# A change to a kernel

A Trainium2 kernel in Tile. Each change is traced through the code before it is run; then its result is given, and at the end why.

## The inputs

The reference program's inputs, by name, type and shape:

~~~text
L0_attn_x_seq: float32 [4, 1024, 128]
L0_attn_Wq: float32 [128, 128]
L0_attn_bq: float32 [128]
L0_attn_Wk: float32 [128, 128]
L0_attn_bk: float32 [128]
L0_attn_Wv: float32 [128, 128]
L0_attn_bv: float32 [128]
L0_attn_gamma: float32 []
L0_ffn_w_router: float32 [8, 128]
L0_ffn_w1: float32 [8, 128, 176]
L0_ffn_w2: float32 [8, 176, 128]
L0_ffn_w3: float32 [8, 128, 176]
L0_c: float32 [4, 128]
L0_wmod: float32 [128, 768]
L1_attn_Wq: float32 [4, 128, 128]
L1_attn_bq: float32 [4, 128]
L1_attn_Wk: float32 [4, 128, 128]
L1_attn_bk: float32 [4, 128]
L1_attn_Wv: float32 [4, 128, 128]
L1_attn_bv: float32 [4, 128]
L1_attn_Wo: float32 [4, 128, 128]
L1_attn_bo: float32 [4, 128]
L1_attn_W1: float32 [4, 128, 512]
L1_attn_b1: float32 [4, 512]
L1_attn_W2: float32 [4, 512, 128]
L1_attn_b2: float32 [4, 128]
L1_attn_g1: float32 [4, 128]
L1_attn_be1: float32 [4, 128]
L1_attn_g2: float32 [4, 128]
L1_attn_be2: float32 [4, 128]
L1_attn_gf: float32 [128]
L1_attn_bef: float32 [128]
L1_ffn_Wr: float32 [128, 8]
L1_ffn_br: float32 [8]
L1_ffn_W1: float32 [8, 128, 256]
L1_ffn_b1: float32 [8, 256]
L1_ffn_W2: float32 [8, 256, 128]
L1_ffn_b2: float32 [8, 128]
L1_c: float32 [4, 128]
L1_wmod: float32 [128, 768]
L2_attn_W_write: float32 [128, 128]
L2_attn_W_read: float32 [128, 128]
L2_attn_W_beta: float32 [1, 128]
L2_attn_decay: float32 [1]
L2_ffn_Wr: float32 [128, 8]
L2_ffn_br: float32 [8]
L2_ffn_W1: float32 [8, 128, 512]
L2_ffn_b1: float32 [8, 512]
L2_ffn_W2: float32 [8, 512, 128]
L2_ffn_b2: float32 [8, 128]
L2_c: float32 [4, 128]
L2_wmod: float32 [128, 768]
L3_attn_Wq: float32 [128, 128]
L3_attn_bq: float32 [128]
L3_attn_Wk: float32 [128, 128]
L3_attn_bk: float32 [128]
L3_attn_Wv: float32 [128, 128]
L3_attn_bv: float32 [128]
L3_attn_Wa: float32 [1, 128]
L3_attn_ba: float32 [1]
L3_attn_Wb: float32 [1, 128]
L3_attn_bb: float32 [1]
L3_attn_Wg: float32 [128, 128]
L3_attn_bg: float32 [128]
L3_attn_Wo: float32 [128, 128]
L3_attn_bo: float32 [128]
L3_ffn_Wp1: float32 [128, 128]
L3_ffn_bp1: float32 [128]
L3_ffn_Wp2: float32 [128, 8]
L3_ffn_bp2: float32 [8]
L3_ffn_W1: float32 [8, 128, 256]
L3_ffn_b1: float32 [8, 256]
L3_ffn_W2: float32 [8, 256, 128]
L3_ffn_b2: float32 [8, 128]
L3_ffn_Wo: float32 [128, 128]
L3_ffn_bo: float32 [128]
L3_c: float32 [4, 128]
L3_wmod: float32 [128, 768]
~~~

## The kernel

This version passes the check below. Parts that the changes do not touch are left out, as marked.

~~~python
from contextlib import ExitStack
import numpy as np
import concourse.bass as bass
import concourse.tile as tile
from concourse import mybir
from concourse._compat import with_exitstack
F32 = mybir.dt.float32
I32 = mybir.dt.int32
AF = mybir.ActivationFunctionType
ALU = mybir.AluOpType
AX = mybir.AxisListType
P = 128
B = 4
T = 1024
NS = T // P
NT = B * T
NC = NT // 512
NTL = NT // P
E = 8
L0H = 176
L0J = E * L0H // P
L1L = 4
ROUTE, LAST, EXPERT = 30, 52, 40
GATES = 4
BIG = 3.0e38
def _layout(spec):
    at, n = {}, 0
    for name, width in spec:
        at[name] = (n, n + width)
        n += width
    return at, n
_CONST, _CONST_N = _layout(
    [("ident", P), ("rank8", E), ("iota8", E), ("pidx", 1), ("p1", 1), ("n128", 1),
     ("mu", P), ("hm", 4), ("hsel", 16), ("bm", P), ("e_ji", P), ("e_ij", P), ("row1", P), ("lvl", 7 * P)]
)
_COLS_SPEC = [(f"c{i}", B) for i in range(4)] + [("l0_bq", 1), ("l0_bk", 1)]
for _i in range(L1L):
    _COLS_SPEC += [(f"l1_{n}{_i}", 1) for n in ("bq", "bk", "bo", "b2", "g1", "be1", "g2", "be2")]
    _COLS_SPEC += [(f"l1_b1{_i}", 4)]
_COLS_SPEC += [("l1_gf", 1), ("l1_bef", 1), ("l1f_b1", 2 * E)]
_COLS_SPEC += [(f"l3_{n}", 1) for n in ("bq", "bk", "bg", "bo", "fbp1", "fbo")]
_COLS, _COLS_N = _layout(_COLS_SPEC)
_ROWS, _ROWS_N = _layout(
    [("l0_gamma", 1), ("l0_bk", P), ("l0_bv", P), ("l1_bv", L1L * P), ("l1f_br", E), ("l2_decay", 1),
     ("l2f_br", E), ("l3_bv", P), ("l3_bab", 2), ("l3f_bp2", E)]
)
_W0, _W0_N = _layout(
    [("wq", P), ("wk", P), ("wkv", 2 * P), ("wr", E), ("w1", E * L0H), ("w3", E * L0H), ("w2", L0J * P),
     ("sel", E * L0H)]
)
_W1, _W1_N = _layout(
    [("wq", L1L * P), ("wk", L1L * P), ("wv", L1L * P), ("wo", L1L * P), ("w1", L1L * 4 * P),
     ("w2", L1L * 4 * P), ("wr", E), ("fw1", E * 2 * P), ("fw2", E * 2 * P), ("fb2", P)]
)
_W2, _W2_N = _layout([("wwrite", P), ("wbeta", 1), ("wread", P), ("wr", E)])
_W3, _W3_N = _layout(
    [("wq", P), ("wk", P), ("wv", P), ("wab", 2), ("wg", P), ("wo", P), ("wp1", P), ("wp2", E), ("fwo", P)]
)
G2_N = 512 + 512 + 4 + 1
G3_N = 256 + 256 + 2 + 1
def _constants():
    i = np.arange(P)
    out = np.zeros((P, _CONST_N), np.float32)
    def put(name, a):
        lo, hi = _CONST[name]
        out[:, lo:hi] = np.asarray(a, np.float32).reshape(P, hi - lo)
    row, col = i[:, None], i[None, :]
    put("ident", row == col)
    put("mu", row <= col)
    lvl = []
    for k in range(7):
        s = 1 << k
        lvl.append((row // (2 * s) == col // (2 * s)) & ((row // s) % 2 == 1) & ((col // s) % 2 == 0))
    put("lvl", np.stack(lvl, 1))
    put("e_ji", np.maximum(col - row, 0))
    put("e_ij", np.maximum(row - col, 0))
    put("row1", np.broadcast_to(col + 1, (P, P)))
    put("n128", np.full(P, P))
    put("p1", i + 1)
    put("pidx", i)
    put("iota8", np.broadcast_to(np.arange(E), (P, E)))
# ... lines 82 to 89 left out
class Flow:
# ... lines 91 to 94 left out
    def __init__(self):
        self.clock = dict.fromkeys(("PE", "DVE", "ACT", "POOL", "SP"), 0.0)
        self.free, self.marks, self.table = {}, {}, None
# ... lines 98 to 103 left out
    def mark(self, key, later=0.0):
        self.marks[key] = self.at + later
    def _start(self, chain):
# ... lines 107 to 116 left out
        if what == "wait":
            return max(chain["t"], self.marks[arg]) if arg in self.marks else None
# ... lines 119 to 123 left out
    def run(self, chains):
        live = [{"gen": g, "t": 0.0, "want": None, "rank": 0.0, "no": i} for i, g in enumerate(chains)]
        while live:
# ... lines 127 to 137 left out
            first = min(s for s, _ in ready)
            at, c = next((s, c) for s, c in ready if s <= first + self.SLACK)
# ... lines 140 to 168 left out
def run(table=None, **engines):
    return ("run", (table, engines))
# ... lines 171 to 175 left out
def rank(r):
    return ("rank", r)
def spawn(chain):
    return ("spawn", chain)
def wait(key):
    return ("wait", key)
# ... lines 182 to 193 left out
def adaln_stack_kernel(ctx: ExitStack, tc: tile.TileContext, a):
# ... lines 195 to 198 left out
    lnp = ctx.enter_context(tc.tile_pool(name="norm", bufs=2))
# ... lines 200 to 238 left out
    first = _CONST["rank8"][0], _ROWS["l1_bv"][0]
    nc.scalar.dma_start(cols, a["cols"])
    nc.sync.dma_start(cst[:, : first[0]], a["consts"][:, : first[0]])
    nc.scalar.dma_start(rows[:, : first[1]], a["rows"][: first[1]].partition_broadcast(P))
# ... lines 243 to 262 left out
    x4, h4 = steps(x), steps(h)
    def chunk(t, c):
        return t[:, c * 512 : (c + 1) * 512]
    def load_x(lo, hi):
        nc.sync.dma_start(x4[:, :, lo:hi, :], steps(a["x"])[:, :, lo:hi, :])
# ... lines 268 to 286 left out
    mods = [cp.tile([P, 6, B], F32, name=f"mod{i}") for i in range(4)]
# ... lines 288 to 306 left out
    with tc.tile_pool(name="modp", bufs=1) as mp:
# ... lines 308 to 310 left out
        nc.scalar.dma_start(cst[:, first[0] :], a["consts"][:, first[0] :])
# ... lines 312 to 315 left out
        nc.scalar.dma_start(rows[:, first[1] :], a["rows"][first[1] :].partition_broadcast(P))
# ... lines 317 to 330 left out
    def layernorm(src, dst, affine):
# ... lines 332 to 345 left out
        if len(affine) == 1:
            S.activation(dst, v4(xn), AF.Identity, scale=affine[0][0], bias=affine[0][1])
        else:
            for t in range(4):
                S.activation(
                    dst[:, t, :], xn[:, t * P : (t + 1) * P], AF.Identity, scale=affine[t][0], bias=affine[t][1]
                )
    def mod_col(i, k, b):
        return mods[i][:, k, b : b + 1]
    def ln_step(i, n):
        layernorm(x4[:, :, n, :], h4[:, :, n, :], [(mod_col(i, 1, b), mod_col(i, 0, b)) for b in range(B)])
    def ln_chunk(i, c):
        b = c // 2
        layernorm(v4(chunk(x, c)), v4(chunk(h, c)), [(mod_col(i, 4, b), mod_col(i, 3, b))])
    def add_gated_step(i, n, val):
        for b in range(B):
            V.scalar_tensor_tensor(x4[:, b, n, :], val[:, b, :], mod_col(i, 2, b), x4[:, b, n, :], ALU.mult, ALU.add)
    def add_gated_chunk(i, c, val):
        V.scalar_tensor_tensor(chunk(x, c), val, mod_col(i, 5, c // 2), chunk(x, c), ALU.mult, ALU.add)
# ... lines 365 to 371 left out
    def stock(fl, kind, n, shape=(P, B, P), dt=F32):
# ... lines 373 to 379 left out
    def norm(fl, src, dst, affine):
        xb = yield from one("xt")
        pb = yield from one("ps")
        p = v4(pb.t)
        yield run(PE=4 * TR_LEN)
        for t in range(4):
            PE.transpose(p[:, t, :], src[:, t, :], ident)
        xt = xb.t
        yield run(ACT=COPY_LEN)
        S.copy(xt, p)
        fl.give(pb)
        st, mv = (yield from one("st")), (yield from one("mv"))
        ve, rs = (yield from one("ve")), (yield from one("rs"))
        yield run(DVE=1.74)
        for t in range(4):
            V.bn_stats(st.t[:, t, :], xt[:, t, :])
        for t in range(4):
            V.bn_aggr(mv.t[:, t, :], st.t[:, t, :])
        yield run(POOL=1.3)
        G.tensor_scalar(ve.t, mv.t[:, :, 1], 1e-5, None, ALU.add)
        G.tensor_tensor(rs.t, ve.t, mhalf, ALU.pow)
        yield run(DVE=4 * STT_LEN)
        for t in range(4):
            V.tensor_scalar(
                xt[:, t, :], xt[:, t, :], mv.t[:, t, 0:1], rs.t[:, t : t + 1], ALU.subtract, ALU.mult
            )
        fl.give(st, mv, ve, rs)
        pb = yield from one("ps")
        p = v4(pb.t)
        yield run(PE=4 * TR_LEN)
        for t in range(4):
            PE.transpose(p[:, t, :], xt[:, t, :], ident)
        fl.give(xb)
        if len(affine) == 1:
            yield run(ACT=0.78)
            S.activation(dst, p, AF.Identity, scale=affine[0][0], bias=affine[0][1])
        else:
            yield run(ACT=2.28)
            for t in range(4):
                S.activation(dst[:, t, :], p[:, t, :], AF.Identity, scale=affine[t][0], bias=affine[t][1])
        fl.give(pb)
# ... lines 421 to 427 left out
    def route_stock(fl, n_gd=3, n_gt=2):
# ... lines 429 to 438 left out
    def route(fl, n, wr, bias):
# ... lines 440 to 444 left out
        yield run(PE=0.8)
        for b in range(B):
            mm(lg[:, b, :], h4[:, b, n, :], wr)
        yield run(DVE=0.5)
# ... lines 449 to 479 left out
        yield run(PE=4 * TR_LEN)
# ... lines 481 to 483 left out
        yield run(ACT=COPY_LEN)
        S.copy(flat(gt.t)[:E, :], pb.t[:E, :])
        fl.give(pb)
        yield run(SP=0.2)
        nc.sync.dma_start(gd.t, flat(gt.t)[:E, :])
        fl.mark(("gates", n), 2.5)
        return gt, gd
    def l0():
        pw_rows = [once(f"pw{i}", (P, P // 2 + P)) for i in range(2)]
        g2, grow = small("pw_g", (P, 8)), once("pw_row", (P, P))
        dec, g128 = pw_rows[1][:, P // 2 :], g2[:, 7:8]
        dw = dec[:, P - 1 : P]
        fl = flow()
        psum = banks()
        fl.stock("ps", psum[:7])
        fl.stock("po", psum[7:])
        norm_stock(fl, 3)
        route_stock(fl)
        fl.stock("o", [v4(norm_tile(tag)) for tag in ("ln_xc", "ln_sq", "ln_xn")])
        for kind, n in (("q", 2), ("k", 1), ("kd", 2), ("at", 2), ("qs", 2)):
            stock(fl, kind, n)
        stock(fl, "va", 2, (P, B, P + 1))
        stock(fl, "s", 2, (P, B, P + 1))
        stock(fl, "rd", 2, (P, 2))
        stock(fl, "fu", 4, (P, 512))
        stock(fl, "gate", 12, (P, 512))
        stock(fl, "wm", 1, (P, 6 * P))
        for b in fl.free["va"]:
            G.memset(b.t[:, :, P : P + 1], 1.0)
        ready, states, routed, gates, pos = {}, {-1: None}, {}, {}, {}
        def powers():
            half_p = P // 2
            yield rank(-1.5)
            V.tensor_copy(g2[:, 0:1], R("l0_gamma"))
            yield run(DVE=7 * 0.1)
            for k in range(1, 8):
                V.tensor_tensor(g2[:, k : k + 1], g2[:, k - 1 : k], g2[:, k - 1 : k], ALU.mult)
            for t in pw_rows:
                G.memset(t[:, :half_p], 0.0)
            G.tensor_copy(pw_rows[0][:, half_p:], ident)
            for k in range(7):
                src, dst, s = pw_rows[k % 2], pw_rows[1 - k % 2], 1 << k
                yield run(DVE=0.35)
                V.scalar_tensor_tensor(
                    dst[:, half_p:], src[:, half_p - s : half_p - s + P], g2[:, k : k + 1], src[:, half_p:],
                    ALU.mult, ALU.add,
                )
            fl.mark("dec")
            V.tensor_copy(grow[:, 0:1], g2[:, 0:1])
            for k in range(7):
                s = 1 << k
                yield run(DVE=0.16)
                V.tensor_scalar(grow[:, s : 2 * s], grow[:, :s], g2[:, k : k + 1], None, ALU.mult)
            fl.mark("grow")
        def affine(k):
            return [(mod_col(0, k + 1, b), mod_col(0, k, b)) for b in range(B)]
        def modulations():
            yield wait(("po", 3))
            for i in range(1, 4):
                yield rank(NS + i)
                wm = yield from one("wm")
                yield run(SP=0.2)
                nc.sync.dma_start(wm.t, a[f"wmod{i}"])
                fl.mark(("wm", i), 12.0)
                yield wait(("wm", i))
                pb = yield from one("ps")
                yield run("silu", PE=6 * 0.22, DVE=3.0, ACT=0.3)
                modulate(i, wm.t, pb.t[:, : 6 * B].rearrange("p (k b) -> p k b", b=B))
                fl.give(wm, pb)
        def prep(w):
            for n in range(w, NS, 2):
                yield rank(n - 2)
                yield from norm(fl, x4[:, :, n, :], h4[:, :, n, :], affine(0))
                yield from prep_step(n)
        def prep_step(n):
            hn = h4[:, :, n, :]
            qb, kb = (yield from one("q")), (yield from one("k"))
            for o, nm in ((qb, "q"), (kb, "k")):
                pb = yield from one("ps")
                yield run(PE=mm_len(512))
                mm(v4(pb.t), W(0, "w" + nm), hn)
                yield run(ACT=act_len(512))
                S.activation(o.t, v4(pb.t), AF.Relu, bias=C("l0_b" + nm))
                fl.give(pb)
            yield wait("dec")
            va, kd = (yield from one("va")), (yield from one("kd"))
            pv, pk = yield take("ps", 2)
            yield run(PE=4 * mm_len(P) + 4 * TR_LEN)
            for b in range(B):
                mm(v4(pv.t)[:, b, :], h4[:, b, n, :], W(0, "wkv", 1))
            for b in range(B):
                PE.transpose(v4(pk.t)[:, b, :], kb.t[:, b, :], ident)
            yield run(DVE=dve_len(512), ACT=act_len(512))
            V.tensor_tensor(va.t[:, :, :P], v4(pv.t), rep(R("l0_bv"), B), ALU.add)
            S.activation(kd.t, v4(pk.t), AF.Copy, scale=dw)
            fl.give(pv, pk)
            at = yield from one("at")
            pb = yield from one("ps")
            yield run(PE=4 * mm_len(P))
            for b in range(B):
                mm(v4(pb.t)[:, b, :], kb.t[:, b, :], qb.t[:, b, :])
            yield run(DVE=dve_len(512))
            V.tensor_tensor(at.t, v4(pb.t), rep(dec, B), ALU.mult)
            fl.give(pb, kb)
            qs = None
            if n:
                yield wait("grow")
                qs = yield from one("qs")
                yield run(POOL=pool_len(512))
                G.tensor_tensor(qs.t, qb.t, rep(grow, B), ALU.mult)
            fl.give(qb)
            ready[n] = va, kd, at, qs
            fl.mark(("prep", n))
        def halves_of(pbs):
            return [pb.t[:, : 2 * (P + 1)].rearrange("p (a b) -> p a b", a=2) for pb in pbs]
        def state():
            for n in range(NS - 1):
                yield rank(n - 2)
                yield wait(("prep", n))
                va, kd, _, _ = ready[n]
                s = yield from one("s")
                pbs = yield take("ps", 2)
                yield run(PE=4 * mm_len(P + 1))
                for b in range(B):
                    mm(halves_of(pbs)[b // 2][:, b % 2, :], kd.t[:, b, :], va.t[:, b, :])
                yield run(DVE=2 * dve_len(2 * P + 2))
                for i, p in enumerate(halves_of(pbs)):
                    b2 = slice(2 * i, 2 * i + 2)
                    if n:
                        V.scalar_tensor_tensor(s.t[:, b2, :], states[n - 1].t[:, b2, :], g128, p, ALU.mult, ALU.add)
                    else:
                        V.tensor_copy(s.t[:, b2, :], p)
                fl.give(*pbs)
                states[n] = s
                fl.mark(("s", n))
        def attn():
            for n in range(NS):
                yield rank(n - 1)
                yield wait(("prep", n))
                va, kd, at, qs = ready.pop(n)
                if n:
                    yield wait(("s", n - 1))
                s = states[n - 1]
                o = yield from one("o")
                pbs = yield take("ps", 2)
                yield run(PE=(1.79 if n else 0.9))
                for b in range(B):
                    p = halves_of(pbs)[b // 2][:, b % 2, :]
                    mm(p, at.t[:, b, :], va.t[:, b, :], True, n == 0)
                    if n:
                        mm(p, qs.t[:, b, :], s.t[:, b, :], False, True)
                rds = yield take("rd", 2)
                yield run(DVE=0.7)
                for rd, p in zip(rds, halves_of(pbs)):
                    V.tensor_scalar(rd.t, p[:, :, P], 1e-6, None, ALU.add)
                    V.reciprocal(rd.t, rd.t)
                yield run(ACT=4 * 0.39)
                for b in range(B):
                    p = halves_of(pbs)[b // 2][:, b % 2, :P]
                    S.activation(o.t[:, b, :], p, AF.Copy, scale=rds[b // 2].t[:, b % 2 : b % 2 + 1])
                fl.give(*pbs, *rds, at)
                if n:
                    fl.give(qs)
                if n < NS - 1:
                    yield wait(("s", n))
                fl.give(va, kd)
                if n:
                    fl.give(s)
                pb = yield from one("ps")
                yield run(PE=4 * TR_LEN)
                for b in range(B):
                    PE.transpose(v4(pb.t)[:, b, :], o.t[:, b, :], ident)
                fl.give(o)
                yield run(DVE=4 * STT_LEN)
                add_gated_step(0, n, v4(pb.t))
                fl.give(pb)
                fl.mark(("x", n))
        def router():
            for n in range(NS):
                yield rank(n)
                yield wait(("x", n))
                yield from norm(fl, x4[:, :, n, :], h4[:, :, n, :], affine(3))
                gt, gd = yield from route(fl, n, W(0, "wr"), None)
                fl.give(gt)
                routed[n] = gd
                fl.mark(("routed", n))
        def gate_loads():
            for n in range(NS):
                yield rank(n)
                yield wait(("gates", n))
                yield wait(("routed", n))
                gd = routed.pop(n)
                for j in range(L0J):
                    g = yield from one("gate")
                    lo = j * P
                    cuts = [lo] + [e * L0H for e in range(E + 1) if lo < e * L0H < lo + P] + [lo + P]
                    yield run(SP=0.2 * len(cuts))
                    for c0, c1 in zip(cuts, cuts[1:]):
                        e = c0 // L0H
                        nc.sync.dma_start(g.t[c0 - lo : c1 - lo, :], gd.t[e, :].partition_broadcast(c1 - c0))
                    gates[n, j] = g
                    fl.mark(("gate", n, j), 3.0)
                fl.give(gd)
        def experts(w, ways):
            for i in range(w, NS * L0J, ways):
                n, j = divmod(i, L0J)
                yield rank(n + 4 + j / L0J)
                yield wait(("gate", n, j))
                hn = h4[:, :, n, :]
                u = yield from one("fu")
                pa, pb = yield take("ps", 2)
                yield run(PE=2 * mm_len(512))
                mm(v4(pa.t), W(0, "w1", j), hn)
                mm(v4(pb.t), W(0, "w3", j), hn)
                yield run("silu", ACT=act_len(512))
                S.activation(u.t, pa.t, AF.Silu)
                yield run(DVE=dve_len(512))
                V.tensor_tensor(u.t, u.t, pb.t, ALU.mult)
                fl.give(pa, pb)
                g = gates.pop((n, j))
                yield run(POOL=pool_len(512))
                G.tensor_tensor(u.t, u.t, g.t, ALU.mult)
                fl.give(g)
                if n not in pos:
                    pos[n] = None
                    pos[n] = [(yield from one("po")), 0]
                    fl.mark(("po", n))
                yield wait(("po", n))
                yield run(PE=mm_len(512))
                po, k = pos[n]
                mm(po.t, W(0, "w2", j), u.t, k == 0, k == L0J - 1)
                pos[n][1] += 1
                fl.give(u)
                if k == L0J - 1:
                    yield run(DVE=4 * STT_LEN)
                    for b in range(B):
                        V.scalar_tensor_tensor(
# ... lines 721 to 728 stand in the diff
                        ("y1", 2), ("fu", 5)):
            stock(fl, kind, n)
        stock(fl, "fe", 1, (P, 2, B, P))
        stock(fl, "a3", 2, (P, 3, B, P))
        three = new(wide, [P, 3 * 512], "three", bufs=1)
        fl.stock("ps", [ps() for _ in range(3)])
        fl.stock("acc", [acc()])
        fl.stock("sp", [[three[:, 512 * i : 512 * i + 512] for i in range(3)] + [acc()]])
        norm_stock(fl, 3)
        fl.stock("az", [v4(norm_tile(tag)) for tag in ("ln_xc", "ln_sq", "ln_xn")])
        stock(fl, "qx", 2, (P, 4, B, P))
        stock(fl, "vz", 2, (P, B, 544))
        stock(fl, "ard", 2, (P, B, 16))
        for b in fl.free["vz"]:
# ... lines 743 to 753 stand in the diff
                    yield rank(l * NS + n + ahead)
                    yield wait(("y", l, n))
                    yield from prep_step(l, n)
        def prep_step(l, n):
            yn = y4[:, :, n, :]
            qb, kb = (yield from one("aq")), (yield from one("ak"))
            eb = yield from one("fe")
            es = [eb.t[:, i] for i in range(2)]
            for e, o, nm in zip(es, (qb, kb), "qk"):
                pb = yield from one("ps")
                yield run(PE=mm_len(512))
                mm(v4(pb.t), W(1, "w" + nm, l), yn)
                yield run(DVE=dve_len(512), ACT=act_len(512))
                V.tensor_scalar(flat(e), pb.t, C(f"l1_b{nm}{l}"), 0.0, ALU.add, ALU.min)
                S.activation(flat(o.t), pb.t, AF.Relu, bias=C(f"l1_b{nm}{l}"))
                fl.give(pb)
            vb = yield from one("av")
            vp = yield from one("ps")
            yield run(PE=4 * mm_len(P))
            for b in range(B):
                mm(v4(vp.t)[:, b, :], y4[:, b, n, :], W(1, "wv", l))
            yield run("exp", ACT=1.1)
            both = eb.t.rearrange("p i b t -> p (i b t)")
            S.activation(both, both, AF.Exp)
            yield run(POOL=2 * pool_len(512))
            for e, o in zip(es, (qb, kb)):
                G.tensor_tensor(o.t, o.t, e, ALU.add)
            fl.give(eb)
            q, k = qb.t, kb.t
            lo = _ROWS["l1_bv"][0] + l * P
            yield run(DVE=dve_len(512))
            V.tensor_tensor(vb.t, v4(vp.t), rep(rows[:, lo : lo + P], B), ALU.add)
            fl.give(vp)
            kt = yield from one("akt")
            kp = yield from one("ps")
            yield run(PE=4 * TR_LEN)
            for b in range(B):
                PE.transpose(v4(kp.t)[:, b, :], k[:, b, :], ident)
            yield run(ACT=COPY_LEN)
            S.copy(kt.t, v4(kp.t))
            fl.give(kp)
            if n or l:
                yield wait(("ks", l, n - 1) if n else ("ks", l - 1, NS - 1))
            qc = yield from one("tmp")
            cb = yield from one("ps")
            cum = v4(cb.t)
            yield run(PE=4 * mm_len(P))
            for b in range(B):
                mm(cum[:, b, :], kt.t[:, b, :], mu)
            if n:
                yield run(DVE=4 * STT_LEN + 0.15)
                for b in range(B):
                    V.scalar_tensor_tensor(
# ... lines 807 to 902 left out
        def state():
            for l, n in every:
                yield rank(l * NS + n)
                yield wait(("aprep", l, n))
                _, _, kt, vb, _, _, _ = ready[l, n]
                if n < NS - 1:
                    if n:
                        t = yield from one("tmp")
                    kp = yield from one("ps")
                    yield run(PE=4 * mm_len(P))
                    for b in range(B):
                        mm(v4(kp.t)[:, b, :], kt.t[:, b, :], vb.t[:, b, :])
                    if n:
                        yield run(DVE=dve_len(512))
                        V.tensor_tensor(t.t, v4(kp.t), rep(K("bm"), B), ALU.mult)
                        fl.give(kp)
                        yield wait(("inter", l, n))
                        yield run(POOL=pool_len(512))
                        G.tensor_tensor(kv, kv, t.t, ALU.add)
                        fl.give(t)
                    else:
                        if l:
                            yield wait(("inter", l - 1, NS - 1))
                        yield run(DVE=dve_len(512))
                        V.tensor_tensor(kv, v4(kp.t), rep(K("bm"), B), ALU.mult)
                        fl.give(kp)
                fl.give(kt, vb)
                fl.mark(("kv", l, n))
        def values():
            for l, n in every:
# ... lines 933 to 936 left out
                if n:
                    yield wait(("kv", l, n - 1))
                    q = ready[l, n][0].t
                    yield run(PE=4 * mm_len(P))
                    for b in range(B):
                        PE.matmul(
                            num[:, b, :], kv[:, b, :], q[:, b, :], start=b == 0, stop=False, skip_group_check=True
# ... lines 944 to 962 left out
        def attn_out():
            for l, n in every:
                yield rank(l * NS + n)
                yield wait(("num", l, n))
                nb = nums.pop((l, n))
                qb, kb, kt, vb, rb, qx, vz = ready.pop((l, n))
                at = yield from one("tmp")
                yield run(DVE=dve_len(512))
                V.tensor_tensor(at.t, v4(nb.t), rb.t, ALU.mult)
                fl.give(nb, qb, kb, rb, qx, vz)
                z = yield from one("az")
                pb = yield from one("ps")
                yield run(PE=mm_len(512))
                mm(v4(pb.t), W(1, "wo", l), at.t)
                fl.give(at)
                yield run(DVE=dve_len(512))
                V.scalar_tensor_tensor(z.t, v4(pb.t), C(f"l1_bo{l}"), y4[:, :, n, :], ALU.add, ALU.add)
                fl.give(pb)
                ready["z", l, n] = z
                fl.mark(("z", l, n))
        def tail(which):
            for l in range(L1L):
                for n in range(which, NS, 2):
                    yield rank(l * NS + n + behind)
                    yield wait(("z", l, n))
                    yield from tail_step(l, n, ready.pop(("z", l, n)))
        def tail_step(l, n, z):
            y1 = yield from one("y1")
            yield from norm(fl, z.t, y1.t, [(C(f"l1_g1{l}"), C(f"l1_be1{l}"))])
            fl.give(z)
            us = []
            for f in range(4):
                u = yield from one("fu")
                pb = yield from one("ps")
                yield run(PE=mm_len(512))
                mm(pb.t, W(1, "w1", 4 * l + f), flat(y1.t))
                yield run("gelu", ACT=act_len(512))
                S.activation(flat(u.t), pb.t, AF.Gelu, bias=C(f"l1_b1{l}", f))
                fl.give(pb)
                us.append(u)
            po = yield from one("ps")
            for f in range(4):
                yield run(PE=mm_len(512))
                mm(po.t, W(1, "w2", 4 * l + f), flat(us[f].t), f == 0, f == 3)
                fl.give(us[f])
            yield run(DVE=dve_len(512))
            V.scalar_tensor_tensor(flat(y1.t), po.t, C(f"l1_b2{l}"), flat(y1.t), ALU.add, ALU.add)
            fl.give(po)
            yn = y4[:, :, n, :]
            yield from norm(fl, y1.t, yn, [(C(f"l1_g2{l}"), C(f"l1_be2{l}"))])
            fl.give(y1)
            fl.mark(("y", l + 1, n))
            if l == L1L - 1:
                o = yield from one("y1")
                yield from norm(fl, yn, o.t, [(C("l1_gf"), C("l1_bef"))])
                yield run(DVE=4 * STT_LEN)
                add_gated_step(1, n, o.t)
# ... lines 1020 to 1026 stand in the diff
        for kind in ("po", "gate", "gt", "gb"):
            fl.free.setdefault(kind, [])
        routed, gates, pos, biases = {}, {}, {}, {}
        def router():
            for n in range(NS):
                yield rank(ROUTE + n)
                yield wait(("x", 1, n))
                affine = [(mod_col(1, 4, b), mod_col(1, 3, b)) for b in range(B)]
                yield from norm(fl, x4[:, :, n, :], h4[:, :, n, :], affine)
                gt, gd = yield from route(fl, n, W(1, "wr"), R("l1f_br"))
                fl.give(gt)
                routed[n] = gd
                fl.mark(("routed", n))
        def gate_loads():
            for n in range(NS):
                yield rank(ROUTE + n)
                yield wait(("gates", n))
                yield wait(("routed", n))
                gd = routed.pop(n)
                gb = yield from one("gb")
                yield run(SP=0.2)
                nc.sync.dma_start(gb.t[:E, :], gd.t)
                biases[n] = gb
                fl.mark(("bias", n), 3.0)
                for e in range(E):
                    g = yield from one("gate")
                    yield run(SP=0.2)
                    nc.sync.dma_start(flat(g.t), gd.t[e, :].partition_broadcast(P))
                    gates[n, e] = g
                    fl.mark(("gate", n, e), 3.0)
                fl.give(gd)
        def experts(w, ways):
            for i in range(w, NS * E, ways):
                n, e = divmod(i, E)
                yield rank(EXPERT + n + e / E)
                yield wait(("gate", n, e))
                hn = h4[:, :, n, :]
                g = gates.pop((n, e))
                if n not in pos:
                    pos[n] = None
                    yield wait(("bias", n))
                    pos[n] = [(yield from one("po")), 0]
                    yield run(PE=mm_len(512))
                    gb = biases.pop(n)
                    mm(pos[n][0].t, W(1, "fb2")[:E, :], flat(gb.t)[:E, :], True, False)
                    fl.give(gb)
                    fl.mark(("po", n))
                yield wait(("po", n))
                us = yield take("fu", 2)
                for j, u in enumerate(us):
                    pa = yield from one("ps")
                    yield run(PE=mm_len(512))
                    mm(v4(pa.t), W(1, "fw1", 2 * e + j), hn)
                    yield run(ACT=act_len(512))
                    S.activation(flat(u.t), pa.t, AF.Relu, bias=C("l1f_b1", 2 * e + j))
                    fl.give(pa)
                yield run(DVE=dve_len(512), POOL=pool_len(512))
                V.tensor_tensor(us[0].t, us[0].t, g.t, ALU.mult)
                G.tensor_tensor(us[1].t, us[1].t, g.t, ALU.mult)
                fl.give(g)
                yield run(PE=2 * mm_len(512))
                po, k = pos[n]
                for j, u in enumerate(us):
                    mm(po.t, W(1, "fw2", 2 * e + j), flat(u.t), False, k == E - 1 and j == 1)
                pos[n][1] += 1
                fl.give(*us)
                if k == E - 1:
                    yield run(DVE=4 * STT_LEN)
                    for b in range(B):
                        V.scalar_tensor_tensor(
                            x4[:, b, n, :], v4(po.t)[:, b, :], mod_col(1, 5, b), x4[:, b, n, :], ALU.mult, ALU.add
                        )
                    fl.give(po)
                    fl.mark(("xe", n))
        return [router(), gate_loads()] + [experts(w, 3) for w in range(3)]
# ... lines 1102 to 1114 left out
        yield run(PE=4 * TR_LEN)
        for b in range(B):
            PE.transpose(v4(pb.t)[:, b, :], lv[0].t[:, b, :], ident)
        yield run(DVE=dve_len(512))
# ... lines 1119 to 1145 left out
        yield run(PE=4 * 0.13 + 4 * 0.07)
# ... lines 1147 to 1150 left out
        yield run(ACT=2 * 0.37)
# ... lines 1152 to 1155 left out
        yield run(PE=4 * 0.13)
        for b in range(B):
            mm(v4(pb.t)[lo, b, lo], tb.t[lo, b, lo], db.t[lo, b, lo])
        yield run(DVE=0.45)
# ... lines 1160 to 1172 left out
        yield run(PE=4 * TR_LEN)
        for b in range(B):
            PE.transpose(v4(pb.t)[:, b, :], src[:, b, :], ident)
        yield run(ACT=COPY_LEN)
# ... lines 1177 to 1180 left out
        yield run(DVE=2.14)
# ... lines 1182 to 1188 left out
        yield run(POOL=1.0)
        G.tensor_tensor(rn.t, ns.t, mhalf, ALU.pow)
        yield run(DVE=4 * STT_LEN)
# ... lines 1192 to 1195 left out
        yield run(PE=4 * TR_LEN)
        for b in range(B):
            PE.transpose(v4(pb.t)[:, b, :], kt[:, b, :], ident)
        yield run(ACT=COPY_LEN)
# ... lines 1200 to 1202 left out
        yield run(DVE=4 * STT_LEN)
# ... lines 1204 to 1218 left out
    def l2_l3(fl, ways):
# ... lines 1220 to 1240 left out
        def norms2(w):
            for n in range(w, NS, 2):
                yield rank(LAST + n - 2)
                yield wait(("xe", n))
                affine = [(mod_col(2, 1, b), mod_col(2, 0, b)) for b in range(B)]
                yield from norm(fl, x4[:, :, n, :], h4[:, :, n, :], affine)
# ... lines 1247 to 1253 left out
        def prep_step2(n, w):
            hn = h4[:, :, n, :]
# ... lines 1256 to 1259 left out
            for half in range(2):
# ... lines 1261 to 1263 left out
                for j in range(2):
                    mm(p[:, j, :], h4[:, 2 * half + j, n, :], w2v)
# ... lines 1266 to 1312 left out
            fl.mark(("prep", 2, n))
        w2v = wts[2][:, _W2["wwrite"][0] : _W2["wbeta"][1]]
        news2, states2 = {}, {-1: None}
        def state2():
            for n in range(NS):
                yield rank(LAST + 0 + n - 4)
                yield wait(("prep", 2, n))
# ... lines 1320 to 1354 left out
        def out2():
            for n in range(NS):
# ... lines 1357 to 1374 left out
                V.tensor_tensor(o2.t, v4(pb.t), h4[:, :, n, :], ALU.add)
# ... lines 1376 to 1383 left out
        experts = {}
        def norms2f():
            for n in range(NS):
                yield rank(LAST + n - 1)
                yield wait(("x", 2, n))
                affine = [(mod_col(2, 4, b), mod_col(2, 3, b)) for b in range(B)]
                yield from norm(fl, x4[:, :, n, :], h4[:, :, n, :], affine)
                yield run(DVE=dve_len(512) + 0.15)
                V.tensor_reduce(part if n else mean, h4[:, :, n, :], AX.X, ALU.add)
# ... lines 1393 to 1395 left out
        def choose2():
# ... lines 1397 to 1415 left out
            experts[2] = ws
            fl.mark("experts2", 2.0)
        order = [2 * b + half for half in range(2) for b in range(B)]
        def ffn2(w):
            for i in range(w, NC, 2):
# ... lines 1421 to 1423 left out
                wt = experts[2][c // 2].t
                hc = chunk(h, c)
                po = yield from one("ps")
                for f in range(4):
# ... lines 1428 to 1435 left out
                    mm(po.t, wt[:, 512 + f * P : 512 + (f + 1) * P], flat(u.t), f == 0, f == 3)
# ... lines 1437 to 1439 left out
                S.activation(flat(o.t), po.t, AF.Identity, bias=wt[:, 1028:1029])
                fl.give(po)
# ... lines 1442 to 1445 left out
                if i == NC - 1:
                    for k in range(NC):
                        yield wait(("x3", k))
                    fl.give(*experts.pop(2))
        def norms3(w):
            for i in range(w, NC, 2):
# ... lines 1452 to 1454 left out
                affine = [(mod_col(3, 1, c // 2), mod_col(3, 0, c // 2))]
                yield from norm(fl, v4(chunk(x, c)), v4(chunk(h, c)), affine)
# ... lines 1457 to 1465 left out
        def prep_step3(n, w):
            hn = h4[:, :, n, :]
# ... lines 1468 to 1479 left out
            for half in range(2):
# ... lines 1481 to 1483 left out
                for j in range(2):
                    mm(p[:, j, :], h4[:, 2 * half + j, n, :], w3v)
# ... lines 1486 to 1578 left out
            fl.mark(("prep", 3, n))
        def state3():
            for n in range(NS):
                yield rank(LAST + 20 + n - 4)
                yield wait(("prep", 3, n))
# ... lines 1584 to 1635 left out
        def out3():
            for n in range(NS):
# ... lines 1638 to 1666 left out
                mm(v4(pb.t), W(3, "wg"), h4[:, :, n, :])
# ... lines 1668 to 1691 left out
        def norms3f():
            for n in range(NS):
                yield rank(LAST + 19 + n)
                yield wait(("x", 3, n))
                affine = [(mod_col(3, 4, b), mod_col(3, 3, b)) for b in range(B)]
                yield from norm(fl, x4[:, :, n, :], h4[:, :, n, :], affine)
            fl.mark("last")
        def choose3():
# ... lines 1700 to 1731 left out
            experts[3] = ws
            fl.mark("experts3", 2.0)
        def ffn3(w):
            for c in range(w, NC, 3):
                yield rank(LAST + 40 + c)
                yield wait("experts3")
                wt = experts[3][c // 2].t
                hc = chunk(h, c)
                po = yield from one("ps")
                for f in range(2):
# ... lines 1742 to 1749 left out
                    mm(po.t, wt[:, 256 + f * P : 256 + (f + 1) * P], flat(u.t), f == 0, f == 1)
# ... lines 1751 to 1753 left out
                S.activation(flat(o.t), po.t, AF.Identity, bias=wt[:, 514:515])
                fl.give(po)
# ... lines 1756 to 1767 left out
        chains = [choose2(), choose3(), state2(), out2(), state3(), out3()]
        chains += [prep2(w) for w in range(ways)] + [norms2(w) for w in range(2)] + [norms2f()]
        chains += [ffn2(w) for w in range(2)] + [norms3(w) for w in range(2)]
        chains += [prep3(w) for w in range(ways)] + [norms3f()] + [ffn3(w) for w in range(3)]
        return chains
    def rest():
        nonlocal wide
        ways = 3
        fl = flow()
        attn, kv = l1_attn(fl)
        chains = attn + l1_ffn(fl) + l2_l3(fl, ways)
# ... lines 1779 to 1799 left out
        def over(mark, kind, n, cut=whole, to=None):
# ... lines 1801 to 1805 left out
        def weights_over():
# ... lines 1807 to 1818 left out
            for n in range(NS):
                yield wait(("xe", n))
            hand_over([wts[1][:, lo["wr"] + G2_N * k : lo["wr"] + G2_N * (k + 1)] for k in range(4)], "w")
        def banks_over():
# ... lines 1823 to 1826 left out
            hand_over([quad.t[3]], "po")
# ... lines 1828 to 1830 left out
        def gates_over():
            yield rank(99)
            yield wait(("xe", NS - 1))
# ... lines 1834 to 1836 left out
            for _ in range(2):
                b = yield from one("po")
# ... lines 1839 to 1844 left out
        chains += [banks_over(), weights_over(), gates_over()]
        chains += [over(prepared, *k) for k in (("aq", 3), ("ak", 3), ("akt", 2), ("av", 2), ("rb", 2), ("rde", 1))]
        chains += [over(prepared, "fe", 1, quarters), over(prepared, "qx", 2, quarters), over(prepared, "vz", 2, quarters)]
        chains += [over(("num", *last), "a1", 2), over(("num", *last), "a3", 2, quarters)]
        chains += [over(spread_out, "tmp", 2), over(("x", 1, NS - 1), "y1", 2), over(("num", *last), "acc", 1, whole, "po")]
# ... lines 1850 to 1855 left out
        with in_order():
            fl.run(chains + [norm_tiles_over()])
# ... lines 1858 to 1950 left out
~~~

## The check

Each version is built for the chip and then run in the instruction-level simulator with its race detector on. The run must end, and the outputs must be finite and agree with the reference within bounds. A version can fail by a data race, a semaphore race, a deadlock, NaN or inf, wrong values, a read of memory that it has not written, or a refusal by the build. The simulator fills memory that was never written with NaN and refuses most reads of bytes that still belong to an earlier tile. Tile gives a tile its slot at its first write; tiles of one tag take their slots in the order in which the code first writes them, while other ready work may be reordered; a deadlock over slots is found when the kernel is built.

## Change 1, to the kernel above

~~~diff
--- before.py
+++ after.py
@@ -721,8 +721,15 @@
                             x4[:, b, n, :], v4(po.t)[:, b, :], mod_col(0, 5, b), x4[:, b, n, :], ALU.mult, ALU.add
                         )
                     fl.give(po)
+                    fl.mark(("xe", n))
+        def norms1():
+            for n in range(NS):
+                yield rank(n + 4.5)
+                yield wait(("xe", n))
+                affine = [(mod_col(1, 1, b), mod_col(1, 0, b)) for b in range(B)]
+                yield from norm(fl, x4[:, :, n, :], h4[:, :, n, :], affine)
         with in_order():
-            fl.run([powers(), state(), attn(), prep(0), prep(1), router(), gate_loads(), modulations()] + [experts(w, 4) for w in range(4)])
+            fl.run([powers(), state(), attn(), prep(0), prep(1), router(), gate_loads(), modulations(), norms1()] + [experts(w, 4) for w in range(4)])
     def l1_attn(fl):
         y4 = h4
         for kind, n in (("aq", 3), ("ak", 3), ("akt", 2), ("av", 2), ("rb", 2), ("tmp", 2), ("rde", 1), ("a1", 2),
@@ -743,11 +750,8 @@
             G.memset(b.t, 0.0)
         kv, ks = once("kv", (P, B, P)), once("ks", (P, B))
         ahead, behind = -3, 1
-        def first():
-            for n in range(NS):
-                yield rank(n + ahead)
-                yield from norm(fl, x4[:, :, n, :], y4[:, :, n, :], [(mod_col(1, 1, b), mod_col(1, 0, b)) for b in range(B)])
-                fl.mark(("y", 0, n))
+        for n in range(NS):
+            fl.marks["y", 0, n] = 0.0
         def prep(which):
             for l in range(L1L):
                 for n in range(which, NS, 2):
@@ -1020,7 +1024,7 @@
                 fl.give(o)
                 fl.mark(("x", 1, n))
         chains = [attn_out(), state(), values(), mask_dve(), mask_act(), scores()]
-        return chains + [tail(0), tail(1), prep(0), prep(1), first()], kv
+        return chains + [tail(0), tail(1), prep(0), prep(1)], kv
     def l1_ffn(fl):
         route_stock(fl, NS, 0)
         stock(fl, "rex", 2, (P, B, E))
~~~

### Trace

1. The diff, hunk by hunk.
- Hunk 1a: l0's `experts` sets the mark `("xe", n)` after the last gated add into `x4[:, b, n, :]`.
- Hunk 1b: a new chain `norms1` joins l0's `fl.run`. For n = 0..7 it waits on `("xe", n)` and runs `norm` from `x4[:, :, n, :]` into `h4[:, :, n, :]`, with scale and bias from `mod_col(1, 1, b)` and `mod_col(1, 0, b)`. It draws on the stocks "xt", "ps", "st", "mv", "ve", "rs".
- Hunk 2: `first()` is removed from `l1_attn`, and the marks `("y", 0, n)` are preset to 0.0.
- Hunk 3: `first()` leaves the chain list.

2. The moved read is of `mods[1]`. The tile comes from `cp.tile([P, 6, B], F32, name=f"mod{i}")`. In l0 the call that names index 1 is `modulate(i, wm.t, ...)` in `modulations()`, for i in 1..3. The body of `modulate` and most of the `modp` block are left out. Before the change, `first()` read `mods[1]` in `rest()`, in a separate flow. Now reader and writer are chains of one flow, and the order in which their instructions are traced is whatever `Flow.run` picks. Tile builds dependencies from the traced access history, so a read traced before the write is not made to wait for it. The question: does a mark tie `norms1` to `modulate(1, ...)`?

3. The marks. `modulations()` sets only `("wm", i)`, right after the DMA, and no mark after `modulate`. `norms1` waits only on `("xe", n)`. No wait joins the two chains, so the order follows from the earliest start times that the marks allow.

4. Earliest point for `modulate(1)`. The chain opens with `yield wait(("po", 3))`. That mark is set when the first expert of step 3 obtains a "po" buffer. The stock is `fl.stock("po", psum[7:])`; seven banks go to "ps" through `psum[:7]` and PSUM has eight, so "po" holds one bank. Step 0 takes it and returns it in `fl.give(po)` at k = L0J − 1 = 10 (L0J = 8·176/128 = 11). The very next line is the new `fl.mark(("xe", 0))`. Step 1 can take the bank only after that give, step 2 after step 1's give, step 3 after step 2's. So `("po", 3)` is set only after `("xe", 0)`, `("xe", 1)` and `("xe", 2)` exist.

5. After `("po", 3)` the chain takes "wm", issues the DMA, and marks `("wm", 1)` with `later` = 12.0. `wait` returns `max(chain["t"], self.marks[arg])`, so `modulate(1)` starts at least 12.0 model units after `("po", 3)`.

6. Earliest point for the read in `norms1`, n = 0. It is released at `("xe", 0)`. The activations that read `mods[1]` are the last instructions of `norm`: `S.activation(dst[:, t, :], p[:, t, :], AF.Identity, scale=affine[t][0], bias=affine[t][1])`. Ahead of them lie two rounds of four transposes, one copy, DVE 1.74, POOL 1.3 and four `tensor_scalar` instructions. Between `("xe", 0)` and `("po", 3)` lie two whole expert steps: 22 items, each with three 512-column matmuls, a Silu, a DVE multiply and a Pool multiply. The 12.0 comes on top of that.

7. Can rank or stock contention hold `norms1` back that long? `run` picks `next((s, c) for s, c in ready if s <= first + self.SLACK)`, so the start time selects the candidates, and a chain waiting on an unset mark returns None and is no candidate. The ordering of `ready` and the value of SLACK are left out. The printed ranks are 4.5 for `norms1` at n = 0, 5 + j/11 and 6 + j/11 for the experts of steps 1 and 2, and NS + 1 = 9 for `modulations` at i = 1. With the lowest numbers given to the earliest work (`powers` −1.5, `prep` n − 2), `norms1` n = 0 precedes all of these. "xt" has stock through `norm_stock(fl, 3)`, and each norm returns its buffers without waiting on `norms1`'s marks. The norm for n = 0 is therefore traced well before `modulate(1)`, and its four activations read `mods[1][:, 1, b]` and `mods[1][:, 0, b]` with no writer earlier in the trace.

8. Middle and last trips. n = 1 is released at `("xe", 1)` and n = 2 at `("xe", 2)`, both before `("po", 3)`, so they are exposed too. By n = 7, `modulate(1)` has very likely been traced, and that read is ordered after the write by Tile.

9. How the fault shows. `mods[1]` has no printed write before the read at n = 0, so that first access is a read of a tile that nothing has written. The later `modulate(1)` is ordered behind it as write-after-read, so this is not a race. The bytes are either unwritten or still another tile's, which is refused. The uninitialised read comes first. A refusal at build time for a tile read before its first write depends on the builder and is not shown.

10. The write to `h4[:, :, n, :]` in l0. Its readers are `route` and the `w1`/`w3` matmuls of all 11 experts of step n. `pos[n][1]` reaches 10 only after ten `w2` matmuls, each traced after its own reads of `hn`, so `("xe", n)` follows every read and the overwrite is safe.

11. The read of `x4[:, :, n, :]` follows the four `scalar_tensor_tensor` adds, since the mark stands after them. Closed by that line's position.

12. Deadlock in the flow. `norm` holds at most one "ps" bank, with "xt" taken first, and gives the bank back without a mark wait. Nothing in l0 waits on `norms1`, so no cycle is added.

13. The removed `first()` carried no waits and set only `("y", 0, n)`. The preset marks let `prep` start at once, on `y4 = h4` written in l0. `rest()` calls `flow()` anew, so l0's `("xe", n)` marks do not release `norms2` or `gates_over` early, provided `flow()` builds a new `Flow`, whose `__init__` empties `marks`.

14. Weighing. Steps 10 to 13 close. The single "po" bank forces `modulate(1)` behind `("xe", 2)` plus 12.0, while `norms1` reads `mods[1]` shortly after `("xe", 0)`. The forecast is a failure by a read of never-written memory in the first `norms1` activation, with NaN as the next most likely form.

Verdict before the run: it reads memory that it has not written, or goes out of bounds (chance of passing: 6 in 100).

### Result

The version read memory that it had not written, or went out of bounds.

~~~text
RuntimeError: Attempt to read data for sbuf tensor mod1_96 (id: 16) accessed memory that's uninitialized
~~~

## Trying a fix

Steps 3 and 7 found it: "mod1_96" is `mods[1]`, read uninitialized by the `norms1` activations because no mark orders them behind `modulate(1, ...)`. The repair supplies that mark and a wait on it; `modulations` and `norms1` are the two ends that lack them.

~~~diff
--- before.py
+++ after.py
@@ -551,4 +551,5 @@
                 modulate(i, wm.t, pb.t[:, : 6 * B].rearrange("p (k b) -> p k b", b=B))
                 fl.give(wm, pb)
+                fl.mark(("mod", i))
         def prep(w):
             for n in range(w, NS, 2):
@@ -724,4 +725,5 @@
                     fl.mark(("xe", n))
         def norms1():
+            yield wait(("mod", 1))
             for n in range(NS):
                 yield rank(n + 4.5)
~~~

The first norm of `norms1` can be traced only after `modulate(1, ...)`, so Tile sees the write before the read. The chain holds no buffer while it waits, and `modulations` and the experts wait on nothing from `norms1`, so no cycle arises. No tile is added. What remains is a fault hidden behind the first one, for example in how `prep` of layer 1 is ordered without `first()`; that appears unlikely. Chance of passing: 90 in 100.

The patched version passed the check.

The run confirms that the mark and the wait remove the uninitialized read and that no further fault showed in the simulator; the patched version was not run on a chip. The patch cures the fault and keeps every norm of the change in l0. It gives up the start of the first norms at their own `("xe", n)`: all now follow `modulate` for i = 1. The wait could equally stand in the loop, before `yield from norm`.

## Why change 1 failed

The rule comes from the code: chains of one `fl.run` are traced in the order that marks and start times allow, and Tile makes a read wait only for writes traced before it. In the original kernel the same read stood in the chains of `rest()`, a separate flow from the one that runs `modulations()`, which kept it behind the write. That `l0()` is called before `rest()` is inferred, since the lines that call them are left out.

A chip would be harmed too (not run): stale SBUF bytes would serve as scale and bias for layer 1's input.

The trace in hindsight. Steps 3 to 5 decided it: no mark joins the chains, and the single "po" bank puts `modulate` for i = 1 behind `("xe", 2)` plus 12.0.

Step 6 is false in "two whole expert steps". All 22 `w2` matmuls lie in that span, but up to three items of step 1, on the other three chains, can finish `w1`, `w3`, Silu and both multiplies before `("xe", 0)`. Step 10 is false in "all 11 experts": there are 8 experts (`E = 8`), and 11 is `L0J`, the number of 128-wide slices of their hidden columns. It also leaves out readers of `h4[:, :, n, :]`: the matmuls of `prep_step` read it too, but they are traced before `("prep", n)`, so the step's conclusion stands.

Steps 2 and 9 rested on left-out lines (`modulate`, the `modp` block), step 4 on `banks()`, step 7 on the ordering of `ready` and SLACK, step 13 on `flow()`. The message settles step 9's doubts: `mods[1]` was unwritten, and the build did not refuse.

To carry over. When a chain is moved into an earlier flow, list every tile it reads, scale and bias columns included, and find the chain that writes each one. Where the writer now runs in the same flow, check that the first read can be traced only after the write, by a wait on a mark set after the write or by a chain of other waits or handed-over buffers that leads back to it.
